# A change to a kernel

A Trainium2 kernel in raw Bass. Each change is traced through the code before it is run; then its result is given, and at the end why.

## The inputs

From the reference program:

~~~python
kernel_name = 'mk_xattn_ffn_d2_seqx_r8_c9b1b0'
~~~

The reference program's inputs, by name, type and shape:

~~~text
x: float32 [4, 512, 128]
ctx_768: float32 [4, 77, 96]
L0_xattn_Wq: float32 [128, 128]
L0_xattn_bq: float32 [128]
L0_xattn_Wk: float32 [96, 128]
L0_xattn_bk: float32 [128]
L0_xattn_Wv: float32 [96, 128]
L0_xattn_bv: float32 [128]
L0_xattn_Wo: float32 [128, 128]
L0_xattn_bo: float32 [128]
L0_ffn_Ws1: float32 [128, 64]
L0_ffn_Ws2: float32 [64, 128]
L0_ffn_W1: float32 [8, 128, 64]
L0_ffn_W2: float32 [8, 64, 128]
L0_ffn_Wr: float32 [128, 8]
L1_xattn_Wq: float32 [128, 128]
L1_xattn_bq: float32 [128]
L1_xattn_Wk: float32 [96, 128]
L1_xattn_bk: float32 [128]
L1_xattn_Wv: float32 [96, 128]
L1_xattn_bv: float32 [128]
L1_ffn_Ws: float32 [128, 8]
L1_ffn_bs: float32 [8]
L1_ffn_W1: float32 [8, 128, 512]
L1_ffn_b1: float32 [8, 512]
L1_ffn_W2: float32 [8, 512, 128]
L1_ffn_b2: float32 [8, 128]
~~~

## The kernel

This version passes the check below. Parts that the changes do not touch are left out, as marked.

~~~python
from contextlib import ExitStack
import numpy as np
import concourse.bass as bass
from concourse import mybir
F32 = mybir.dt.float32
BF16 = mybir.dt.bfloat16
F16 = mybir.dt.float16
I32 = mybir.dt.int32
U16 = mybir.dt.uint16
ALU = mybir.AluOpType
ACT = mybir.ActivationFunctionType
X = mybir.AxisListType.X
P = 128
B, T, D = 4, 512, 128
J = T // P
NT = B * J
NK, DC = 77, 96
H = 16
HD = D // H
HK = H * NK
G = 4
GH = H // G
GK = GH * NK
# ... lines 24 to 29 stand in the diff
FC = F // P
CAP = B * T // E
SH = CAP // P
# ... lines 33 to 39 stand in the diff
FAST, SLOTS = 2, CH
GROUPS = ((0, 0, 1), (0, 1, 2)) + tuple((e, 0, SH) for e in range(1, E))
NG = len(GROUPS)
# ... lines 43 to 51 left out
def constants():
    r = np.arange(P)
    ident = np.eye(P, dtype=np.float32)
    head_mask = (r[:, None] // HD == np.arange(H)[None]).astype(np.float32)
    part_mask = (r[:, None] % GD // HD == np.arange(GH)[None]).astype(np.float32)
    rows = np.arange(GC)[None, :, None] * CW + r[:, None, None]
# ... lines 58 to 63 left out
    before = (same & (r[:, None] % NT < r[None] % NT)).astype(np.float32)
# ... lines 65 to 68 left out
    c16 = np.ascontiguousarray(np.concatenate([ident, prefix, before, ones, same, slots], 1).view(np.uint16)[:, 1::2])
# ... lines 70 to 79 left out
def program(nc, a, out):
    NSTEP = BITS // FAST
    K = 1 << FAST
    with ExitStack() as ctx:
        def sb(name, shape, dt=F32):
            return ctx.enter_context(nc.sbuf_tensor(name, shape, dt))
        def sem(name):
            return ctx.enter_context(nc.semaphore(name))
        gather_rows = nc.dram_tensor("gather_rows", (B * T, ROW), F32).ap()
        psum = ctx.enter_context(nc.psum_tensor("psum", [P, 8, 512], F32))
        bank = [psum[:, i, :] for i in range(8)]
        NV = GC * GD
        c32 = sb("c32", [P, P + H + NV + SH + E + GH + 1])
        ident = c32[:, 0:P]
# ... lines 94 to 97 left out
        part_mask = c32[:, P + H + NV + SH + E:P + H + NV + SH + E + GH]
        level = c32[:, P + H + NV + SH + E + GH:]
        c16 = sb("c16", [P, 5 * P + CAP], BF16)
        neg_head = sb("neg_head", [P, HK], BF16)
        ident16, prefix, before, ones16, same16 = (c16[:, i * P:(i + 1) * P] for i in range(5))
        slots16 = c16[:, 5 * P:5 * P + CAP]
        tile_rows = sb("tile_rows", [P, E], F16)
        bit_steps = sb("bit_steps", [P, (NSTEP + 1) * K], I32)
        w_kv = sb("w_kv", [DC + 1, 4, D])
        w_q = sb("w_q", [P, 3, D])
# ... lines 108 to 115 left out
        b1_rows = sb("b1_rows", [E * FC, P])
        b1 = sb("b1", [P, E * FC])
        b2_rows = sb("b2_rows", [P, E, D])
# ... lines 119 to 121 left out
        ctxT = sb("ctxT", [DC + 1, B, WINDOW])
        kT = sb("kT", [P, B, NK])
# ... lines 124 to 131 stand in the diff
        q_lo = sb("q_lo", [P, 2, T], F16)
        q_stack = sb("q_stack", [P, B, G, T], F16)
        v8 = sb("v8", [P, B, GC, G, GD])
        mrow = sb("mrow", [P, 2, J, H], BF16)
        mT = sb("mT", [P, 2, T], BF16)
# ... lines 137 to 151 left out
        xnT = sb("xnT", [P, 4, T])
# ... lines 153 to 162 left out
        p1T = sb("p1T", [NK, T])
# ... lines 164 to 194 left out
        suspect = sb("suspect", [P, 6])
        scratch = xnT[:, 0, 0:E * NT]
        suspect16 = sb("suspect16", [P, 1], BF16)
# ... lines 198 to 220 stand in the diff
        rows_out = [sem(f"rows_out{b}") for b in range(B)]
# ... lines 222 to 229 stand in the diff
        v_ps_done, v8_done = sem("v_ps_done"), sem("v8_done")
        once_ps_done, once_done = sem("once_ps_done"), sem("once_done")
        var_done = [sem(f"var_done{n}") for n in range(4)]
        rstd_done = [sem(f"rstd_done{n}") for n in range(4)]
        xn_done, row_done, centre_done = sem("xn_done"), sem("row_done"), sem("centre_done")
        xnT_ps_done = [sem(f"xnT_ps_done{n}") for n in range(4)]
        xnT_done = [sem(f"xnT_done{n}") for n in range(4)]
        q_ps_done = sem("q_ps_done")
        s_ps_done, max_done, mT_ps_done, mT_done = sem("s_ps_done"), sem("max_done"), sem("mT_ps_done"), sem("mT_done")
# ... lines 239 to 260 left out
        def units(t):
            return [(t, 0, J, tail1_ps, tail2_ps)] if t < B - 1 else [(t + k, *half) for k, half in enumerate(halves)]
# ... lines 263 to 275 stand in the diff
            return dram[b].rearrange("(p j) d -> p j d", j=J)
        PREFIX = (("fetch", 4), ("rstd0", 2), ("norm0", 1), ("turn0", 1), ("turned0", 1), ("query", 1), ("queried", 1), ("score", 3))
# ... lines 278 to 394 left out
        def run_tile(eng, i):
# ... lines 396 to 399 left out
            if eng is nc.vector:
# ... lines 401 to 430 left out
                for n in range(E + 1):
# ... lines 432 to 434 left out
                    scale = spans["sel"][:, n:n + 1] if n < E else 1.0
# ... lines 436 to 529 left out
        def _(sp):
# ... lines 531 to 535 left out
            sp.dma_start(neg_head[0:H, :].bitcast(U16), a["c_neg"]).then_inc(ld_neg, 16)
            for b in range(2, B):
                sp.dma_start(x[:, b * J:(b + 1) * J, :], tokens(a["x"], b)).then_inc(ld_x[b], 16)
            for n, w in ((1, "L1_xattn_Wq"), (2, "L0_xattn_Wo")):
                sp.dma_start(w_q[:, n, :], a[w]).then_inc(ld_q, 16)
            sp.dma_start(b_q[:, 1:2], a["L1_xattn_bq"].rearrange("(d o) -> d o", o=1)).then_inc(ld_q, 16)
            sp.dma_start(bo_rows[:], a["L0_xattn_bo"].rearrange("(o d) -> o d", o=1).broadcast_to([P, D])).then_inc(ld_bo, 16)
            sp.dma_start(w_s1[:], a["L0_ffn_Ws1"]).then_inc(ld_ffn, 16)
            sp.dma_start(w_s2[:], a["L0_ffn_Ws2"]).then_inc(ld_ffn, 16)
# ... lines 545 to 566 stand in the diff
                    stack_queries(ph + 2)
                if ph == B - 1:
                    for e in range(E):
                        sp.dma_start(w1[:, e, :], a["L1_ffn_W1"][e]).then_inc(ld_w[e], 16)
                        sp.dma_start(w2[:, e, :, :], a["L1_ffn_W2"][e].rearrange("(c p) d -> p c d", p=P)).then_inc(ld_w[e], 16)
                t = ph - 2
                if 0 <= t:
                    sp.wait_ge(res3_done, last_unit(t))
                    sp.dma_start(tokens(out, t), res[:, t * J:(t + 1) * J, :]).then_inc(out_base, 16)
# ... lines 576 to 581 left out
            with sp.If(sp.value_load(flag[0:1, 0:1], min_val=0, max_val=1) > 0):
# ... lines 583 to 585 left out
                sp.wait_ge(turn, TURNS_ALL)
            sp.wait_ge(out_add, 16 * SH * E)
        @block.scalar
        def _(act):
            act.dma_start(ctx_in[:], a["ctx_768"].rearrange("b k c -> k b c")).then_inc(ld_ctx, 16)
# ... lines 591 to 598 stand in the diff
                act.wait_ge(xnT_ps_done[n], u + 1)
                nc.scalar.copy(xnT[:, n, cols], ps[:, cols]).then_inc(xnT_done[n], 1)
            act.wait_ge(ctxT_ps_done, 1)
            act.wait_ge(consts_set, 2)
            for o in range(0, WINDOW, NK):
                n = min(NK, WINDOW - o)
# ... lines 605 to 634 stand in the diff
                nc.scalar.activation(hid[:, cols], ps[1][0:F0, cols], ACT.Relu).then_inc(hid_done, 1)
# ... lines 636 to 655 left out
            for ph in range(B):
                b = ph
                for s in range(SLOTS):
# ... lines 659 to 665 left out
                    nc.scalar.activation(pT[0:n, b % 2, s, :], ST_ps[s % 2][0:n, :], ACT.Exp).then_inc(exp_done, 1)
# ... lines 667 to 670 left out
                    if b == 0 and s == 3:
                        act.wait_ge(once_ps_done, 1)
                        nc.scalar.copy(k1T[:].rearrange("p b k -> p (b k)"), tail2_ps[:, 0:B * NK]).then_inc(once_done, 1)
# ... lines 674 to 696 stand in the diff
                    if t >= 0 and s == 6:
                        copy_T(1, t, tail1_ps[0])
# ... lines 699 to 742 left out
            def experts(again):
                for k, (e, h0, h1) in enumerate(GROUPS):
                    n, rows = again * NG + k, slice(h0 * P, h1 * P)
# ... lines 746 to 749 left out
                    for c in range(FC):
                        act.wait_ge(h_ps_done, n * FC + c + 1)
                        nc.scalar.activation(hg[:, k % 2, c, rows], bank[2 + c][:, rows], ACT.Gelu_apprx_tanh,
                                             bias=b1[:, e * FC + c:e * FC + c + 1]).then_inc(gelu_done, 1)
            def indices(again):
                act.wait_ge(own_base_done, again + 1)
                for e in range(E):
# ... lines 757 to 763 stand in the diff
            with act.If(act.value_load(flag[0:1, 0:1], min_val=0, max_val=1) > 0):
# ... lines 765 to 769 left out
                experts(1)
# ... lines 771 to 779 stand in the diff
            def warm_prep(n):
                for _ in range(n):
                    pe.matmul(prep_ps[:, 2 * P:4 * P], ident16, c16[:, 0:2 * P], start=True, stop=True)
# ... lines 783 to 788 left out
            def transposes(n, b, ps, j0=0, j1=J):
                src = xn if n == 0 else res[:, b * J:(b + 1) * J, :]
                for j in range(j0, j1):
                    ins = pe.transpose(ps[:, j * P:(j + 1) * P], src[:, j, :], ident)
                ins.then_inc(xnT_ps_done[n], 1)
# ... lines 794 to 800 stand in the diff
                    pe.wait_ge(mT_done, b - 1)
                    pe.wait_ge(v8_done, b - 2)
                transposes(0, b, prep_ps)
# ... lines 804 to 834 stand in the diff
                for c in range(GC):
                    o = c * CW % NK
                    ins = pe.matmul(v_ps[:, c * D:(c + 1) * D], ctxT[:, b, o:o + CW], w_kv[:, 1, :], start=True, stop=True)
# ... lines 838 to 843 stand in the diff
                c, g = s // G, s % G
                n, o = chunk_rows(c), c * CW
                pe.matmul(ST_ps[s % 2][0:n, :], k_stack[:, b, g].rearrange("p h k -> p (h k)")[:, o:o + n], q_stack[:, b, g, :],
                          start=True, stop=False)
                pe.matmul(ST_ps[s % 2][0:n, :], neg_head[:, g * GK + o:g * GK + o + n], mT[:, b % 2, :], start=False,
                          stop=True).then_inc(st_ps_done, 1)
            def attend(b, c):
# ... lines 851 to 856 stand in the diff
                        pe.wait_ge(top0_done, b)
# ... lines 858 to 872 left out
            def project(u, j0, j1, ps):
# ... lines 874 to 876 left out
                for j in range(j0, j1):
                    ins = pe.matmul(ps[1][:, j * P:(j + 1) * P], attT[:, j * P:(j + 1) * P], w_q[:, 2, :], start=True, stop=True)
                ins.then_inc(wo_ps_done, 1)
# ... lines 880 to 886 stand in the diff
            def hidden(u, j0, j1, ps):
                cols = slice(j0 * P, j1 * P)
                pe.wait_ge(xnT_done[1], u + 1)
                pe.matmul(ps[1][0:F0, cols], w_c[:, 0:F0], xnT[:, 1, cols], start=True, stop=True).then_inc(hid_ps_done, 1)
# ... lines 891 to 914 left out
            def route1(u, j0, j1, ps):
                pe.wait_ge(xnT_done[3], u + 1)
# ... lines 917 to 922 left out
            pe.wait_ge(ld_c32, 16)
            for b in range(B):
# ... lines 925 to 960 stand in the diff
                    if s == 0:
                        maxima_T(b, J - 1)
# ... lines 963 to 971 left out
                    if b + 2 < B and s == prep_slot(b) + 1:
# ... lines 973 to 994 stand in the diff
                    if b == 0 and s == 5:
                        pe.wait_ge(once_done, 1)
# ... lines 997 to 1011 stand in the diff
                        pe.matmul(tail2_ps[:, 0:F0], centre[:], w_s1[:], start=True, stop=True)
                        for n in range(2):
# ... lines 1014 to 1024 stand in the diff
                        if ph == B - 1:
# ... lines 1026 to 1150 left out
            def experts(again):
                rows_T(again, 0)
                for k, (e, h0, h1) in enumerate(GROUPS):
                    n, rows = again * NG + k, slice(h0 * P, h1 * P)
# ... lines 1155 to 1204 left out
        def _(dve):
            count = [0]
            def settle(ins):
                count[0] += 1
                ins.then_inc(dve_chain, 1)
                dve.wait_ge(dve_chain, count[0])
# ... lines 1211 to 1241 left out
                ln_stats(2, t, rtiles(t), j0, j1)
            def scale1(t, u, j0, j1, ps):
# ... lines 1244 to 1250 stand in the diff
                settle(ins)
                dve.tensor_reduce(m1[:, t % 2, j0:j1], p1[:, j0:j1], X, ALU.min).then_inc(sub1_done, 1)
# ... lines 1253 to 1298 left out
            def ln0_apply(b):
                if b >= 1:
                    dve.wait_ge(xnT_ps_done[0], b)
                dve.wait_ge(rstd_done[0], b + 1)
                for j in range(J):
# ... lines 1304 to 1325 stand in the diff
                    ins = dve.tensor_tensor(v8[0:CW, b, c], v_ps[:, c * D:(c + 1) * D].rearrange("p (g d) -> p g d", g=G),
                                            value_mask[0:CW, c, :].unsqueeze(1).broadcast_to([CW, G, GD]), ALU.mult)
# ... lines 1328 to 1333 left out
            with nc.allow_low_precision("a shift of the exponent that numerator and denominator share"):
                dve.memset(mT[:], 0.0).then_inc(consts_set, 1)
                dve.memset(one_neg[:], -1.0)
                dve.memset(half_neg[:], -0.5).then_inc(half_set, 1)
                dve.memset(ctxT[DC:DC + 1, :, :], 1.0).then_inc(consts_set, 1)
                dve.memset(neg_head[:], 0.0).then_inc(consts_set, 1)
                ln0_stats(0)
                dve.wait_ge(ld_k, 32)
# ... lines 1342 to 1388 stand in the diff
                            ln0_apply(b + 3)
                        if b == 0 and s == 6:
                            dve.wait_ge(ld_q, 48)
                            dve.tensor_scalar(bq_rows[:], ident, 0.0, b_q[:, 1:2], ALU.mult, ALU.add)
                            dve.tensor_scalar(centre[:], ident, 1.0 / P, None, ALU.subtract).then_inc(centre_done, 1)
# ... lines 1394 to 1513 left out
                def experts(again):
                    for k, (e, h0, h1) in enumerate(GROUPS):
# ... lines 1516 to 1523 left out
                        if not again and k == 2:
                            dve.wait_ge(flag_ps_done, 1)
                            dve.tensor_scalar(flag[:], flag_ps, 0.5, None, ALU.is_gt).then_inc(flag_done, 1)
                def suspects():
                    settle(dve.tensor_reduce(suspect[:, 0:1], reach[:], X, ALU.max))
                    settle(dve.tensor_scalar(suspect[:, 0:1], suspect[:, 0:1], 0.98 * CLAMP, None, ALU.is_gt))
                    def any_false(ok, column):
# ... lines 1531 to 1543 stand in the diff
                    settle(dve.tensor_tensor(scratch[:, 0:NT], top0[:, :, 0], top0[:, :, 1], ALU.subtract))
# ... lines 1545 to 1549 left out
                    dve.tensor_reduce(suspect16[:], suspect[:, 0:5], X, ALU.max).then_inc(suspect_done, 1)
                dve.wait_ge(ld_rc, 32)
# ... lines 1552 to 1596 left out
        def _(pool):
            count = [0]
            def settle(ins):
                count[0] += 1
                ins.then_inc(pool_chain, 1)
                pool.wait_ge(pool_chain, count[0])
# ... lines 1603 to 1610 left out
            def rows(t, u, j0=0, j1=J):
# ... lines 1612 to 1619 left out
            def stack_keys(b):
                nc.gpsimd.tensor_tensor(k_stack[:, b], k_parts[:, :, b, :].unsqueeze(2).broadcast_to([P, G, GH, NK]),
                                        part_mask.unsqueeze(1).unsqueeze(3).broadcast_to([P, G, GH, NK]), ALU.mult).then_inc(k_stack_done, 1)
            def residual(b):
                nc.gpsimd.tensor_tensor(res[:, b * J:(b + 1) * J, :], x[:, b * J:(b + 1) * J, :],
                                        bo_rows[:].unsqueeze(1).broadcast_to([P, J, D]), ALU.add).then_inc(res0_done, 1)
            def repeat_share(t):
                pool.wait_ge(prob_done, t + 1)
                if t == 0:
                    pool.wait_ge(o_ps_done, B - 1)
                else:
# ... lines 1631 to 1653 stand in the diff
                    if ph >= 1:
                        stack_keys(ph + 1)
# ... lines 1656 to 1738 left out
~~~

## The check

Each version is built for the chip and then run in the instruction-level simulator with its race detector on. The run must end, and the outputs must be finite and agree with the reference within bounds. A version can fail by a data race, a semaphore race, a deadlock, NaN or inf, wrong values, a read of memory that it has not written, or a refusal by the build. The simulator fills memory that was never written with NaN and refuses most reads of bytes that still belong to an earlier tile. The race detector takes semaphore waits and drains, with what follows from them, as order. Queue order serves between TensorE's matmuls and transposes, except in the row-tile case below; on another engine it does not order a compute instruction's write after an earlier compute instruction's read, whatever the distance. It also counts as data races, when nothing orders them, two engines on one PSUM bank and 32-partition quadrant, reads included; two matmuls from different row tiles of one tiling mode into one bank and quadrant; and two Pool instructions in which different Q7 cores both read or both write the same 16 partitions, the cores being counted from each operand's start partition. A wait on an engine's compute instruction covers its earlier compute instructions. Most reads of SBUF or PSUM bytes last written under another tensor's name are refused, padding included.

## Change 1, to the kernel above

~~~diff
--- before.py
+++ after.py
@@ -24,6 +24,7 @@
 GC = -(-GK // P)
 CW = -(-GK // GC)
 CH = G * GC
+PAIRS = J * G // 2
 WINDOW = max(c * CW % NK for c in range(GC)) + CW
 GD = GH * HD
 E, F = 8, 512
@@ -33,7 +34,7 @@
 F0 = 64
 EPS = 1e-5
 CLAMP = 1e4
-PART_MAX = 256.0
+QUERY_MAX, KEY_MAX = 128.0, 16.0
 ROW = D + E
 BITS = 30
 HEAD_GROUPS = ((0, 6), (6, 6), (12, 4))
@@ -124,8 +125,7 @@
         k1T = sb("k1T", [P, B, NK])
         v1 = sb("v1", [NK, B, D])
         w_k4 = sb("w_k4", [DC + 1, G, 4, GD])
-        w_q4 = sb("w_q4", [P, G, 4, GD])
-        b_q4 = sb("b_q4", [P, G])
+        k_max = sb("k_max", [P, B, GH, NK], F16)
         k_parts = sb("k_parts", [P, G, B, NK], F16)
         k_stack = sb("k_stack", [P, B, G, GH, NK], F16)
         q_hi = sb("q_hi", [P, 2, T], F16)
@@ -198,23 +198,25 @@
         flag = sb("flag", [1, 1], I32)
         hg = pT[:, 1, 0:4, :].rearrange("p a t -> p (a t)").rearrange("p (u c n) -> p u c n", u=2, c=FC)
         y = pT[:, 1, 4:8, :].rearrange("p a t -> p (a t)").rearrange("p (e s n) -> p e s n", e=E, s=SH)
-        bq_parts = p1T[0:1, :].rearrange("o (g r d) -> o g r d", g=G, r=4)
-        S_ps, ST_ps = bank[0:2], bank[2:4]
+        ST_ps = bank[2:4]
         flag_ps = bank[7][0:1, 511:512]
         tail2_ps, tail1_ps, prep_ps = bank[4], bank[5:7], bank[7]
         def logits(ps):
             return ps[:, 0:J * E].rearrange("p (j e) -> p j e", j=J)
         v_ps = prep_ps[0:CW, 0:GC * D]
-        mT_ps = prep_ps[0:H, 0:256].bitcast(BF16)
+        mT_ps = [ps[0:H, 0:256].bitcast(BF16) for ps in [tail2_ps] + [prep_ps] * (B - 1)]
         O_ps, den_ps = tail1_ps
         spread_ps = [bank[0], bank[1], bank[6], bank[4]]
         level_ps = bank[6][:, 0:1]
         rank_ps = [(bank[0][:, 0:P], bank[0][:, P:2 * P]), (bank[1][:, 0:3 * P], bank[2][:, 0:3 * P]), (bank[3], bank[7])]
         row_ps = bank[4][:, 0:SH * E].rearrange("p (h e) -> p h e", h=SH)
-        k4_ps, q4_ps = psum[:, 0:G, 0:B * NK], psum[:, G:2 * G, :]
+        kT_ps = bank[0][:, 0:B * NK]
+        k4_first = tail2_ps[:, 0:G * NK].rearrange("p (g k) -> p g k", g=G)
+        LATER = (B - 1) * NK
+        k4_later = psum[:, 5:7, 0:2 * LATER].rearrange("p u (g n) -> p u g n", g=2)
         ld_x = [sem(f"ld_x{b}") for b in range(B)]
         ld_ctx, ld_c32, ld_c16, ld_kv, ld_q, ld_bo = (sem(n) for n in ("ld_ctx", "ld_c32", "ld_c16", "ld_kv", "ld_q", "ld_bo"))
-        ld_neg, ld_k, ld_q0, ld_bq, ld_bq4, bq_ps_done = (sem(n) for n in ("ld_neg", "ld_k", "ld_q0", "ld_bq", "ld_bq4", "bq_ps_done"))
+        ld_neg, ld_k, ld_q0, ld_bq, kT_ps_done, kT_done = (sem(n) for n in ("ld_neg", "ld_k", "ld_q0", "ld_bq", "kT_ps_done", "kT_done"))
         ld_ffn, ld_rt, ld_rc, ld_b1, ld_b2 = (sem(n) for n in ("ld_ffn", "ld_rt", "ld_rc", "ld_b1", "ld_b2"))
         ld_w = [sem(f"ld_w{e}") for e in range(E)]
         out_base, out_add = sem("out_base"), sem("out_add")
@@ -222,8 +224,8 @@
         got_first, got = sem("got_first"), [sem(f"got{e}") for e in range(E)]
         consts_set, ctxT_ps_done, ctxT_done = sem("consts_set"), sem("ctxT_ps_done"), sem("ctxT_done")
         w_4_done = sem("w_4_done")
-        k4_ps_done, k_hi_done, k_lo_done, k_stack_done = (sem(n) for n in ("k4_ps_done", "k_hi_done", "k_lo_done", "k_stack_done"))
-        q4_ps_done, q4_hi_done, q4_lo_done, b_q4_done = (sem(n) for n in ("q4_ps_done", "q4_hi_done", "q4_lo_done", "b_q4_done"))
+        k4_ps_done, k_hi_done, k_lo_done, k_stack_done, k_max_done = (
+            sem(n) for n in ("k4_ps_done", "k_hi_done", "k_lo_done", "k_stack_done", "k_max_done"))
         q_hi_done, q_lo_done = sem("q_hi_done"), sem("q_lo_done")
         q_stack_low = sem("q_stack_low")
         q_stack_done = [sem(f"q_stack_done{b}") for b in range(B)]
@@ -263,13 +265,15 @@
         def moments(n, t):
             return n if n < 3 else 3 + t % 2
         def stacked(eng, b):
-            eng.wait_ge(q_stack_done[b], 192 if b == 1 else 256)
-            if b == 1:
+            eng.wait_ge(q_stack_done[b], 192 if b == 0 else 256)
+            if b == 0:
                 eng.wait_ge(q_stack_low, 64)
         def prep_slot(b):
             return 4 if b == 0 else 1
         def values_slot(b):
             return 2 if b == 0 else 3
+        def score_bank(b, u):
+            return 2 * (u % 2) if b == 0 else 0
         def last_unit(t):
             return t + len(units(t))
         def tokens(dram, b):
@@ -545,22 +549,23 @@
             sp.dma_start(w_r[:, 0, :], a["L0_ffn_Wr"]).then_inc(ld_rt, 16)
             sp.dma_start(w_r[:, 1, :], a["L1_ffn_Ws"]).then_inc(ld_rt, 16)
             sp.dma_start(bs_rows[:], a["L1_ffn_bs"].rearrange("(o d) -> o d", o=1).broadcast_to([P, E])).then_inc(ld_rt, 16)
-            sp.dma_start(tile_rows[:], a["c_rows"]).then_inc(ld_rc, 16)
-            sp.dma_start(bit_steps[:], a["c_bits"]).then_inc(ld_rc, 16)
-            sp.dma_start(b1_rows[:], a["L1_ffn_b1"].rearrange("e (c p) -> (e c) p", p=P)).then_inc(ld_b1, 16)
-            sp.dma_start(b2_rows[:], a["L1_ffn_b2"].rearrange("(o e) d -> o e d", o=1).broadcast_to([P, E, D])).then_inc(ld_b2, 16)
             for n, (w, bias) in enumerate((("L0_xattn_Wv", "L0_xattn_bv"), ("L1_xattn_Wk", "L1_xattn_bk"), ("L1_xattn_Wv", "L1_xattn_bv"))):
                 sp.dma_start(w_kv[0:DC, n + 1, :], a[w]).then_inc(ld_kv, 16)
                 sp.dma_start(w_kv[DC:DC + 1, n + 1, :], a[bias].rearrange("(o d) -> o d", o=1)).then_inc(ld_kv, 16)
             def stack_queries(b):
                 for r, (part, split) in enumerate(((q_hi, q_hi_done), (q_hi, q_hi_done), (q_lo, q_lo_done), (q_lo, q_lo_done))):
-                    if b == 1 and r >= 2:
+                    if b == 0 and r >= 2:
                         continue
                     if r % 2 == 0:
-                        sp.wait_ge(split, b)
+                        sp.wait_ge(split, b + 1)
                     for g in range(G):
                         sp.dma_start(q_stack[r * GD:(r + 1) * GD, b, g, :],
                                      part[g * GD:(g + 1) * GD, b % 2, :]).then_inc(q_stack_done[b], 16)
+            stack_queries(0)
+            sp.dma_start(tile_rows[:], a["c_rows"]).then_inc(ld_rc, 16)
+            sp.dma_start(bit_steps[:], a["c_bits"]).then_inc(ld_rc, 16)
+            sp.dma_start(b1_rows[:], a["L1_ffn_b1"].rearrange("e (c p) -> (e c) p", p=P)).then_inc(ld_b1, 16)
+            sp.dma_start(b2_rows[:], a["L1_ffn_b2"].rearrange("(o e) d -> o e d", o=1).broadcast_to([P, E, D])).then_inc(ld_b2, 16)
             stack_queries(1)
             for ph in range(B + 2):
                 if ph + 2 < B:
@@ -591,8 +596,6 @@
             act.dma_start(c32[:], a["c_f32"]).then_inc(ld_c32, 16)
             act.dma_start(w_kv[0:DC, 0, :], a["L0_xattn_Wk"]).then_inc(ld_k, 16)
             act.dma_start(w_kv[DC:DC + 1, 0, :], a["L0_xattn_bk"].rearrange("(o d) -> o d", o=1)).then_inc(ld_k, 16)
-            act.dma_start(bq_parts.rearrange("o g r d -> o g (r d)"), a["L0_xattn_bq"].rearrange("(o g d) -> o g d", o=1, g=G).unsqueeze(2).broadcast_to([1, G, 4, GD])
-                          ).then_inc(ld_bq4, 16)
             act.dma_start(b_q[:, 0:1], a["L0_xattn_bq"].rearrange("(d o) -> d o", o=1)).then_inc(ld_bq, 16)
             def copy_T(n, u, ps, j0=0, j1=J):
                 cols = slice(j0 * P, j1 * P)
@@ -605,30 +608,26 @@
                 ins = nc.scalar.copy(ctxT[0:DC, :, o:o + n],
                                      tail1_ps[1][0:DC, 0:B * NK].rearrange("p (b k) -> p b k", b=B)[:, :, 0:n])
             ins.then_inc(ctxT_done, 1)
-            for u in range(2):
-                act.wait_ge(k4_ps_done, u + 1)
-                nc.scalar.activation(k_parts[:, 2 * u:2 * u + 2].rearrange("p g b k -> p g (b k)"), k4_ps[:, 2 * u:2 * u + 2, :], ACT.Copy,
-                                     scale=float(HD) ** -0.5).then_inc(k_hi_done, 1)
-            act.wait_ge(bq_ps_done, 1)
-            nc.scalar.copy(b_q4[:], bank[5][:, 0:G]).then_inc(b_q4_done, 1)
+            act.wait_ge(kT_ps_done, 1)
+            nc.scalar.activation(kT[:].rearrange("p b k -> p (b k)"), kT_ps, ACT.Copy, scale=float(HD) ** -0.5).then_inc(kT_done, 1)
+            act.wait_ge(k4_ps_done, 1)
+            nc.scalar.activation(k_parts[:, :, 0, :], k4_first, ACT.Copy, scale=float(HD) ** -0.5).then_inc(k_hi_done, 1)
             copy_T(0, 0, prep_ps)
-            act.wait_ge(b_q4_done, 1)
-            for u in range(2):
-                act.wait_ge(q4_ps_done, u + 1)
-                for g in (2 * u, 2 * u + 1):
-                    ins = nc.scalar.activation(q_stack[:, 0, g, :], q4_ps[:, g, :], ACT.Identity, bias=b_q4[:, g:g + 1])
-                ins.then_inc(q4_hi_done, 1)
             def q_high(b):
-                act.wait_ge(q_ps_done, b)
-                if b >= 3:
+                act.wait_ge(q_ps_done, b + 1)
+                if b >= 2:
                     stacked(act, b - 2)
                 nc.scalar.activation(q_hi[:, b % 2, :], prep_ps[:, :], ACT.Identity, bias=b_q[:, 0:1]).then_inc(q_hi_done, 1)
-            copy_T(0, 1, prep_ps)
             act.wait_ge(ld_bq, 16)
-            q_high(1)
+            q_high(0)
             act.wait_ge(q_lo_done, 1)
             for g in range(G):
-                act.dma_start(q_stack[2 * GD:3 * GD, 1, g, :], q_lo[g * GD:(g + 1) * GD, 1, :]).then_inc(q_stack_done[1], 16)
+                act.dma_start(q_stack[2 * GD:3 * GD, 0, g, :], q_lo[g * GD:(g + 1) * GD, 0, :]).then_inc(q_stack_done[0], 16)
+            copy_T(0, 1, prep_ps)
+            act.wait_ge(k4_ps_done, 2)
+            nc.scalar.activation(k_parts[:, :, 1:, :].rearrange("p (u g) b k -> p u g (b k)", g=2), k4_later, ACT.Copy,
+                                 scale=float(HD) ** -0.5).then_inc(k_hi_done, 1)
+            q_high(1)
             def hidden(t, u, j0, j1, ps):
                 cols = slice(j0 * P, j1 * P)
                 act.wait_ge(hid_ps_done, u + 1)
@@ -674,23 +673,19 @@
                     if b == 0 and s == 5:
                         act.wait_ge(once_ps_done, 2)
                         nc.scalar.copy(v1[:].rearrange("p b k -> p (b k)"), tail2_ps[0:NK, :]).then_inc(once_done, 1)
-                    if b == 0 and s == 7:
+                    if b == 0 and s == 9:
                         act.wait_ge(once_ps_done, 3)
-                        nc.scalar.activation(kT[:].rearrange("p b k -> p (b k)"), tail2_ps[:, 0:B * NK], ACT.Copy,
-                                             scale=float(HD) ** -0.5).then_inc(once_done, 1)
-                    if b == 0 and s == 9:
-                        act.wait_ge(once_ps_done, 4)
                         nc.scalar.copy(b1[:], tail2_ps[:, 0:E * FC]).then_inc(once_done, 1)
                     if b == 1 and s == 1:
-                        act.wait_ge(once_ps_done, 5)
+                        act.wait_ge(once_ps_done, 4)
                         nc.scalar.copy(w_c[:], tail2_ps[:, 0:F0 + 2 * E])
                         nc.scalar.copy(wq1_T[:], tail2_ps[:, P:2 * P]).then_inc(once_done, 1)
                     if b == 1 and s == 4:
-                        act.wait_ge(once_ps_done, 6)
+                        act.wait_ge(once_ps_done, 5)
                         nc.scalar.activation(key_map[:].rearrange("p b k -> p (b k)"), tail2_ps[:, 0:B * NK], ACT.Copy,
                                              scale=-1.0).then_inc(once_done, 1)
                     if b == 1 and s == 6:
-                        act.wait_ge(once_ps_done, 7)
+                        act.wait_ge(once_ps_done, 6)
                         nc.scalar.activation(key_bias[:].rearrange("p b k -> p (b k)"), tail2_ps[:, 0:B * NK], ACT.Copy,
                                              scale=-1.0).then_inc(once_done, 1)
                     t = ph - 1
@@ -757,7 +752,7 @@
                     ins = nc.scalar.activation(cumx[:, e, :], pre[:], ACT.Identity, bias=own_base[:, e:e + 1], scale=own[:, e:e + 1])
                     if e + 1 in [e1 for _, e1 in INDEX_GROUPS]:
                         ins.then_inc(cumx_done, 1)
-            act.wait_ge(once_done, 4)
+            act.wait_ge(once_done, 3)
             indices(0)
             experts(0)
             act.wait_ge(flag_done, 1)
@@ -771,9 +766,8 @@
         @block.tensor
         def _(pe):
             def warm_head(n):
-                src = k_parts[:].rearrange("p g b k -> p (g b k)")
                 for _ in range(n):
-                    pe.matmul(bank[2][:, :], src[:, 0:P], src[:, 0:4 * P], start=True, stop=True)
+                    pe.matmul(tail2_ps[:, 2 * P:4 * P], ident16, c16[:, 0:2 * P], start=True, stop=True)
             def warm_early(n, b):
                 for _ in range(n):
                     pe.matmul(bank[b][:, :], mT[:, 0, 0:P], mT[:, 0, :], start=True, stop=True)
@@ -794,7 +788,7 @@
             def prep_T(b):
                 pe.wait_ge(xn_done, b + 1)
                 if b == 1:
-                    pe.wait_ge(q4_lo_done, 2)
+                    pe.wait_ge(q_lo_done, 1)
                 if b == 2:
                     pe.wait_ge(v8_done, 1)
                 if b >= 3:
@@ -804,31 +798,27 @@
             def prep_q(b):
                 pe.wait_ge(xnT_done[0], b + 1)
                 pe.matmul(prep_ps[:, :], w_q[:, 0, :], xnT[:, 0, :], start=True, stop=True).then_inc(q_ps_done, 1)
-            def scores(b, j, groups=range(G)):
-                if j == 0 and groups[0] == 0:
-                    if b >= 1:
-                        stacked(pe, b)
-                    if b == 0:
-                        pe.wait_ge(k_lo_done, 2)
-                        warm_head(10)
-                    pe.wait_ge(k_stack_done, b + 1)
-                for g in groups:
-                    u = (b * J + j) * G + g
-                    if b == 0 and j == 0 and g % 2 == 0:
-                        pe.wait_ge(q4_lo_done, g // 2 + 1)
-                    if u >= 2:
-                        if b == 0:
-                            warm_head(1)
-                        pe.wait_ge(max_done, u - 1)
-                    pe.matmul(S_ps[u % 2][:, 0:GK], q_stack[:, b, g, j * P:(j + 1) * P],
-                              k_stack[:, b, g].rearrange("p h k -> p (h k)"), start=True, stop=True).then_inc(s_ps_done, 1)
+            def scores(b, u):
+                if u == 0:
+                    pe.wait_ge(q_hi_done, b + 1)
+                    pe.wait_ge(k_max_done, 1 if b == 0 else 2)
+                if b >= 1:
+                    pe.wait_ge(max_done, b * PAIRS + u)
+                elif u >= 2:
+                    warm_head(3)
+                    pe.wait_ge(max_done, u - 1)
+                j, g0, to = u // 2, u % 2 * 2, score_bank(b, u)
+                for k in range(2):
+                    rows = slice((g0 + k) * GD, (g0 + k + 1) * GD)
+                    pe.matmul(bank[to + k][:, 0:GK], q_hi[rows, b % 2, j * P:(j + 1) * P], k_max[rows, b].rearrange("p h k -> p (h k)"),
+                              start=True, stop=True, tile_position=((g0 + k) * GD, 0)).then_inc(s_ps_done, 1)
             def maxima_T(b, j):
-                pe.wait_ge(max_done, G * (b * J + j + 1))
+                pe.wait_ge(max_done, b * PAIRS + 2 * (j + 1))
                 if j == 0:
-                    if b <= 1:
-                        pe.wait_ge(q_lo_done, b + 1)
+                    if b == 1:
+                        pe.wait_ge(q_lo_done, 3)
                     pe.wait_ge(v8_done, b)
-                ins = pe.transpose(mT_ps[:, j * P:(j + 1) * P], mrow[:, b % 2, j, :], ident16)
+                ins = pe.transpose(mT_ps[b][:, j * P:(j + 1) * P], mrow[:, b % 2, j, :], ident16)
                 if j == J - 1:
                     ins.then_inc(mT_ps_done, 1)
             def values(b):
@@ -838,6 +828,8 @@
                 ins.then_inc(v_ps_done, 1)
             def scores_T(b, s):
                 if s == 0:
+                    stacked(pe, b)
+                    pe.wait_ge(k_stack_done, b + 1)
                     pe.wait_ge(mT_done, b + 1)
                 if b * CH + s >= 2:
                     pe.wait_ge(exp_done, b * CH + s - 1)
@@ -851,6 +843,8 @@
                 pe.wait_ge(exp_done, b * CH + (c + 1) * G)
                 if c == 0:
                     pe.wait_ge(v8_done, b + 1)
+                    if b == 0:
+                        pe.wait_ge(k_lo_done, 2)
                     if b >= 1:
                         warm_prep(4)
                         pe.wait_ge(res2_done, b)
@@ -880,7 +874,7 @@
             def residual_T(n, t, u, ps, j0=0, j1=J):
                 pe.wait_ge((None, res1_done, res2_done, res3_done)[n], u + 1)
                 if n == 2 and t == 0:
-                    pe.wait_ge(once_done, 7)
+                    pe.wait_ge(once_done, 6)
                 elif n == 2 and t < B - 2:
                     pe.wait_ge(sub2_done, t)
                 transposes(n, t, ps, j0, j1)
@@ -925,36 +919,35 @@
                 ins = pe.transpose(tail1_ps[1][0:DC, b * NK:(b + 1) * NK], ctx_in[:, b, :], ident[0:NK, 0:NK])
             ins.then_inc(ctxT_ps_done, 1)
             warm_early(4, 2)
+            def keys_later(u):
+                for g in range(2):
+                    ins = pe.matmul(k4_later[:, u, g, :], w_k4[:, 2 * u + g].rearrange("p r d -> p (r d)"), ctxT[:, 1:, 0:NK], start=True, stop=True)
+                return ins
             pe.wait_ge(ctxT_done, 1)
+            pe.wait_ge(ld_k, 32)
+            pe.matmul(kT_ps, w_kv[:, 0, :], ctxT[:, :, 0:NK], start=True, stop=True).then_inc(kT_ps_done, 1)
             pe.wait_ge(w_4_done, 1)
             for g in range(G):
-                ins = pe.matmul(k4_ps[:, g, :], w_k4[:, g].rearrange("p r d -> p (r d)"), ctxT[:, :, 0:NK], start=True, stop=True)
-                if g % 2:
-                    ins.then_inc(k4_ps_done, 1)
-            pe.wait_ge(ld_bq4, 16)
-            for g in range(G):
-                ins = pe.matmul(bank[5][:, g:g + 1], bq_parts[:, g].rearrange("o r d -> o (r d)"), ident[0:1, 0:1], start=True, stop=True)
-            ins.then_inc(bq_ps_done, 1)
+                ins = pe.matmul(k4_first[:, g, :], w_k4[:, g].rearrange("p r d -> p (r d)"), ctxT[:, 0, 0:NK], start=True, stop=True)
+            ins.then_inc(k4_ps_done, 1)
             prep_T(0)
-            pe.wait_ge(xnT_done[0], 1)
-            pe.wait_ge(w_4_done, 2)
-            for g in range(G):
-                ins = pe.matmul(q4_ps[:, g, :], w_q4[:, g].rearrange("p r d -> p (r d)"), xnT[:, 0, :], start=True, stop=True)
-                if g % 2:
-                    ins.then_inc(q4_ps_done, 1)
-            for j in range(J):
-                scores(0, j)
-                if j == 0:
+            keys_later(0)
+            pe.wait_ge(ld_q0, 16)
+            prep_q(0)
+            keys_later(1).then_inc(k4_ps_done, 1)
+            pe.wait_ge(ld_c16, 16)
+            pe.wait_ge(k_lo_done, 1)
+            for u in range(PAIRS):
+                scores(0, u)
+                if u == 3:
                     prep_T(1)
-                if j == 1:
+                if u == 5:
                     prep_q(1)
-                if j == 2:
-                    pe.wait_ge(ld_c16, 16)
-                if j >= 2:
-                    maxima_T(0, j - 2)
+                if u % 2 == 1 and u >= 5:
+                    maxima_T(0, (u - 5) // 2)
             maxima_T(0, J - 2)
             pe.wait_ge(ld_neg, 16)
-            warm_head(3)
+            warm_head(6)
             for ph in range(B):
                 b = ph
                 for s in range(SLOTS):
@@ -973,22 +966,22 @@
                         prep_q(b + 2)
                     if b + 1 < B:
                         if b == 1 and s == 4:
-                            pe.wait_ge(once_done, 6)
+                            pe.wait_ge(once_done, 5)
                             warm(5, 4)
                         if s >= 4:
-                            scores(b + 1, (s - 4) // 2, range((s % 2) * 2, (s % 2) * 2 + 2))
+                            scores(b + 1, s - 4)
                         if b == 0 and s == 8:
                             maxima_T(1, 0)
                         if s in (6, 8, 10) and (b, s) != (0, 6):
                             maxima_T(b + 1, s // 2 - 3)
                     if s == values_slot(b):
                         if b == 0:
-                            pe.wait_ge(mT_done, 1)
+                            pe.wait_ge(q_lo_done, 2)
                             pe.wait_ge(ld_kv, 96)
                         else:
                             if b + 2 < B:
                                 warm(4, 0)
-                            pe.wait_ge(q_lo_done, min(b + 2, B - 1))
+                            pe.wait_ge(q_lo_done, min(b + 3, B))
                         values(b)
                     if b == 0 and s == 3:
                         pe.matmul(tail2_ps[:, 0:B * NK], w_kv[:, 2, :], ctxT[:, :, 0:NK], start=True, stop=True).then_inc(once_ps_done, 1)
@@ -997,15 +990,12 @@
                         for c in range(B):
                             ins = pe.matmul(tail2_ps[0:NK, c * D:(c + 1) * D], ctxT[:, c, 0:NK], w_kv[:, 3, :], start=True, stop=True)
                         ins.then_inc(once_ps_done, 1)
-                    if b == 0 and s == 7:
+                    if b == 0 and s == 9:
                         pe.wait_ge(once_done, 2)
-                        pe.matmul(tail2_ps[:, 0:B * NK], w_kv[:, 0, :], ctxT[:, :, 0:NK], start=True, stop=True).then_inc(once_ps_done, 1)
-                    if b == 0 and s == 9:
-                        pe.wait_ge(once_done, 3)
                         pe.wait_ge(ld_b1, 16)
                         pe.transpose(tail2_ps[:, 0:E * FC], b1_rows[:], ident[0:E * FC, 0:E * FC]).then_inc(once_ps_done, 1)
                     if b == 1 and s == 0:
-                        pe.wait_ge(once_done, 4)
+                        pe.wait_ge(once_done, 3)
                         pe.wait_ge(centre_done, 1)
                         pe.wait_ge(ld_ffn, 32)
                         pe.wait_ge(ld_rt, 48)
@@ -1014,11 +1004,11 @@
                             pe.matmul(tail2_ps[:, F0 + n * E:F0 + (n + 1) * E], centre[:], w_r[:, n, :], start=True, stop=True)
                         pe.matmul(tail2_ps[:, P:2 * P], w_q[:, 1, :], centre[:], start=True, stop=True).then_inc(once_ps_done, 1)
                     if b == 1 and s == 3:
-                        pe.wait_ge(once_done, 5)
+                        pe.wait_ge(once_done, 4)
                         pe.matmul(tail2_ps[:, 0:B * NK], wq1_T[:], k1T[:].rearrange("p b k -> p (b k)"), start=True,
                                   stop=True).then_inc(once_ps_done, 1)
                     if b == 1 and s == 5:
-                        pe.wait_ge(once_done, 6)
+                        pe.wait_ge(once_done, 5)
                         pe.matmul(tail2_ps[:, 0:B * NK], bq_rows[:], k1T[:].rearrange("p b k -> p (b k)"), start=True,
                                   stop=True).then_inc(once_ps_done, 1)
                     if t >= 0 and s == 5:
@@ -1244,7 +1234,7 @@
                 dve.wait_ge(s1_ps_done, u + 1)
                 dve.wait_ge(rstd_done[2], u + 1)
                 if t == 0:
-                    dve.wait_ge(once_done, 7)
+                    dve.wait_ge(once_done, 6)
                 for j in range(j0, j1):
                     ins = dve.scalar_tensor_tensor(p1[:, j], ps[:, j * NK:(j + 1) * NK], rstd[:, 2, j:j + 1], key_bias[:, t, :],
                                                    ALU.mult, ALU.add)
@@ -1304,22 +1294,27 @@
                     ins = dve.tensor_scalar(xn[:, j, :], x[:, b * J + j, :], mv[:, 0, j, 0:1], rstd[:, 0, j:j + 1], ALU.subtract, ALU.mult)
                 ins.then_inc(xn_done, 1)
             def q_low(b):
-                dve.wait_ge(q_hi_done, b)
-                if b >= 3:
+                dve.wait_ge(q_hi_done, b + 1)
+                if b >= 2:
                     stacked(dve, b - 2)
                 dve.scalar_tensor_tensor(q_lo[:, b % 2, :], prep_ps[:, :], b_q[:, 0:1], q_hi[:, b % 2, :], ALU.add,
                                          ALU.subtract).then_inc(q_lo_done, 1)
-            def maxima(b, j, groups=range(G)):
-                for g in groups:
-                    u = (b * J + j) * G + g
-                    dve.wait_ge(s_ps_done, u + 1)
-                    dve.tensor_reduce(mrow[:, b % 2, j, g * GH:(g + 1) * GH], S_ps[u % 2][:, 0:GK].rearrange("p (h k) -> p h k", h=GH),
-                                      X, ALU.max).then_inc(max_done, 1)
+            def maxima(b, u):
+                dve.wait_ge(s_ps_done, 2 * (b * PAIRS + u + 1))
+                to, h0 = score_bank(b, u), u % 2 * 2 * GH
+                dve.tensor_reduce(mrow[:, b % 2, u // 2, h0:h0 + 2 * GH].rearrange("p (c h) -> p c h", c=2),
+                                  psum[:, to:to + 2, 0:GK].rearrange("p c (h k) -> p c h k", h=GH), X, ALU.max).then_inc(max_done, 1)
             def maxima_out(b):
                 dve.wait_ge(mT_ps_done, b + 1)
-                dve.tensor_copy(mT[0:H, b % 2, :], mT_ps).then_inc(mT_done, 1)
+                dve.tensor_copy(mT[0:H, b % 2, :], mT_ps[b]).then_inc(mT_done, 1)
                 dve.tensor_reduce(reach[:, b:b + 1], mrow[:, b % 2].rearrange("p j h -> p (j h)"), X, ALU.max,
                                   apply_absolute_value=True)
+            def keys_low(b0, b1, ps):
+                dve.wait_ge(k_hi_done, 1 if b0 == 0 else 2)
+                for r in (1, 3):
+                    part = k_parts[r * GD:(r + 1) * GD, :, b0:b1, :].rearrange("p (u g) b k -> p u g (b k)", g=2)
+                    ins = dve.scalar_tensor_tensor(part, ps[r * GD:(r + 1) * GD], float(HD) ** -0.5, part, ALU.mult, ALU.subtract)
+                ins.then_inc(k_lo_done, 1)
             def values_out(b):
                 dve.wait_ge(v_ps_done, b + 1)
                 for c in range(GC):
@@ -1342,47 +1337,33 @@
                 dve.tensor_copy(w_k4[:], w_kv[:, 0, :].rearrange("p (g d) -> p g d", g=G).unsqueeze(2).broadcast_to([DC + 1, G, 4, GD])
                                 ).then_inc(w_4_done, 1)
                 ln0_apply(0)
-                dve.wait_ge(ld_q0, 16)
-                dve.tensor_copy(w_q4[:], w_q[:, 0, :].rearrange("p (g d) -> p g d", g=G).unsqueeze(2).broadcast_to([P, G, 4, GD])
-                                ).then_inc(w_4_done, 1)
                 ln0_stats(1)
-                for u in range(2):
-                    dve.wait_ge(k_hi_done, u + 1)
-                    for r in (1, 3):
-                        part = k_parts[r * GD:(r + 1) * GD, 2 * u:2 * u + 2].rearrange("p g b k -> p g (b k)")
-                        ins = dve.scalar_tensor_tensor(part, k4_ps[r * GD:(r + 1) * GD, 2 * u:2 * u + 2, :], float(HD) ** -0.5, part,
-                                                       ALU.mult, ALU.subtract)
-                    ins.then_inc(k_lo_done, 1)
-                dve.wait_ge(b_q4_done, 1)
-                for u in range(2):
-                    dve.wait_ge(q4_hi_done, u + 1)
-                    for g in (2 * u, 2 * u + 1):
-                        part = q_stack[2 * GD:, 0, g, :]
-                        ins = dve.scalar_tensor_tensor(part, q4_ps[2 * GD:, g, :], b_q4[2 * GD:, g:g + 1], part, ALU.add, ALU.subtract)
-                    ins.then_inc(q4_lo_done, 1)
-                maxima(0, 0)
-                maxima(0, 1)
-                maxima(0, 2)
-                q_low(1)
-                maxima(0, 3)
+                keys_low(0, 1, k4_first.rearrange("p (u g) k -> p u g k", g=2))
+                dve.wait_ge(ld_bq, 16)
+                q_low(0)
+                for u in range(PAIRS):
+                    maxima(0, u)
                 for ph in range(B):
                     b = ph
                     for s in range(SLOTS):
                         if s == 0:
                             maxima_out(b)
                             if b == 0:
+                                q_low(1)
                                 ln0_stats(2)
                                 dve.wait_ge(ld_c32, 16)
                                 dve.memset(low, 0.0)
                                 dve.tensor_scalar(mark[:, 0:1], level, 1.0 / RK, None, ALU.mult).then_inc(mark_done, 1)
                         if b + 1 < B and s >= 4:
-                            maxima(b + 1, (s - 4) // 2, range((s % 2) * 2, (s % 2) * 2 + 2))
+                            maxima(b + 1, s - 4)
                         if b + 2 < B and s == prep_slot(b) + 1:
                             q_low(b + 2)
                         if s == values_slot(b) + 1:
                             values_out(b)
+                        if b == 0 and s == 2:
+                            ln0_apply(2)
                         if b == 0 and s == 3:
-                            ln0_apply(2)
+                            keys_low(1, B, k4_later)
                         if b + 3 < B and s == 6:
                             ln0_stats(b + 3)
                         if b + 3 < B and s == 10:
@@ -1531,13 +1512,14 @@
                         settle(dve.tensor_reduce(suspect[:, column:column + 1], ok, X, ALU.min))
                         settle(dve.tensor_scalar(suspect[:, column:column + 1], suspect[:, column:column + 1], -1.0, 1.0, ALU.mult, ALU.add))
                     settle(dve.tensor_reduce(suspect[:, 1:2], kT[:].rearrange("p b k -> p (b k)"), X, ALU.max, apply_absolute_value=True))
+                    settle(dve.tensor_scalar(suspect[:, 1:2], suspect[:, 1:2], QUERY_MAX / KEY_MAX, None, ALU.mult))
                     settle(dve.tensor_reduce(suspect[:, 5:6], w_q[:, 0, :], X, ALU.max, apply_absolute_value=True))
                     settle(dve.tensor_scalar(suspect[:, 5:6], suspect[:, 5:6], float(D), None, ALU.mult))
                     settle(dve.tensor_tensor(suspect[:, 1:2], suspect[:, 1:2], suspect[:, 5:6], ALU.max))
                     settle(dve.tensor_tensor(suspect[:, 1:2], suspect[:, 1:2], b_q[:, 0:1], ALU.max))
                     settle(dve.tensor_scalar(suspect[:, 5:6], b_q[:, 0:1], -1.0, None, ALU.mult))
                     settle(dve.tensor_tensor(suspect[:, 1:2], suspect[:, 1:2], suspect[:, 5:6], ALU.max))
-                    settle(dve.tensor_scalar(suspect[:, 1:2], suspect[:, 1:2], PART_MAX, None, ALU.is_gt))
+                    settle(dve.tensor_scalar(suspect[:, 1:2], suspect[:, 1:2], QUERY_MAX, None, ALU.is_gt))
                     pr = prob[:].rearrange("p e t -> p (e t)")
                     settle(dve.tensor_tensor(scratch, pr, pr, ALU.is_equal))
                     any_false(scratch, 2)
@@ -1631,23 +1613,31 @@
                     pool.wait_ge(spread_ps_done, t)
                 nc.gpsimd.tensor_copy(rep_rows, xrow[:, t % 2, :, D:ROW].unsqueeze(3).broadcast_to([P, J, E, RK])).then_inc(rep_done, 1)
             pool.wait_ge(half_set, 1)
+            def mask_keys(b0, b1):
+                nc.gpsimd.tensor_tensor(k_max[:, b0:b1], kT[:, b0:b1, :].unsqueeze(2).broadcast_to([P, b1 - b0, GH, NK]),
+                                        part_mask.unsqueeze(1).unsqueeze(3).broadcast_to([P, b1 - b0, GH, NK]), ALU.mult).then_inc(k_max_done, 1)
             ln_rstd(0, 0, 0)
+            pool.wait_ge(ld_c32, 16)
+            pool.wait_ge(kT_done, 1)
+            mask_keys(0, 1)
             ln_rstd(0, 1, 1)
-            pool.wait_ge(k_lo_done, 2)
-            pool.wait_ge(ld_c32, 16)
-            stack_keys(0)
             pool.wait_ge(xnT_ps_done[0], 1)
             pool.wait_ge(rstd_done[0], 2)
             for j in range(J):
                 ins = nc.gpsimd.tensor_scalar(xn[:, j, :], x[:, J + j, :], mv[:, 0, j, 0:1], rstd[:, 0, j:j + 1], ALU.subtract, ALU.mult)
             ins.then_inc(xn_done, 1)
-            stack_keys(1)
             pool.wait_ge(q_lo_done, 1)
             for g in range(G):
-                pool.dma_start(q_stack[3 * GD:, 1, g, :], q_lo[g * GD:(g + 1) * GD, 1, :]).then_inc(q_stack_low, 16)
+                pool.dma_start(q_stack[3 * GD:, 0, g, :], q_lo[g * GD:(g + 1) * GD, 0, :]).then_inc(q_stack_low, 16)
+            pool.wait_ge(k_lo_done, 1)
+            stack_keys(0)
+            mask_keys(1, B)
             ln_rstd(0, 2, 2)
+            pool.wait_ge(xn_done, 3)
             pool.wait_ge(ld_bo, 16)
             residual(0)
+            pool.wait_ge(k_lo_done, 2)
+            stack_keys(1)
             for ph in range(B):
                 if ph + 1 < B:
                     residual(ph + 1)
~~~

### Trace

**Step 1. Hunks in order.**
- Constants: PAIRS = J*G/2 = 8; PART_MAX becomes QUERY_MAX 128 and KEY_MAX 16.
- SBUF: `w_q4`, `b_q4` go (2064 B a partition), `k_max` comes (4*4*77*2 = 2464 B). Net 400 B.
- PSUM views: `S_ps`, `k4_ps`, `q4_ps` go. `mT_ps[0]` lies in bank 4, the others in bank 7. `kT_ps` is bank 0, `k4_first` bank 4, `k4_later` banks 5 and 6.
- Semaphores: kT, k_max added; the q4 ones, `ld_bq4` and `bq_ps_done` removed. `stacked` special case moves from b=1 to b=0; `score_bank` added.
- SP: `stack_queries(0)` added, constant loads moved behind it.
- ACT: kT copy, split key copies, `q_high(0)`, once counts lowered by one.
- PE: row-tiled `scores`, new prologue, waits renumbered.
- DVE: `maxima` in pairs, `keys_low` twice, `ln0_apply(2)` at slot 2, suspect limits.
- Pool: `mask_keys`, reordered prologue, waits on `xn_done` 3 and `k_lo_done`.

**Step 2. Shapes.** GD = 32, GK = 308, GC = 3, CW = 103, CH = 12. Slots 4..11 give u = 0..7, exactly PAIRS. `k4_later` holds 2*231 = 462 of 512 columns and `k4_first` 308, so each matmul stays in a bank. A scores matmul contracts 32 rows starting at 0, 32, 64 or 96, with `tile_position` row equal to the start partition, which the Trainium skill's TensorE page requires. Operands are both F16. The `keys_low` and reduce patterns have at most three free dims.

**Step 3. Are row tiles colliding in a bank?** For b=0, even u puts groups 0,1 in banks 0,1; odd u puts groups 2,3 in banks 2,3. Each bank sees one row tile. u=2 waits `max_done` 1, which is maxima of u=0, the previous user. For b>=1 all u use banks 0,1, so bank 0 sees tile 0 then tile 2. `pe.wait_ge(max_done, b * PAIRS + u)` demands that the immediately preceding maxima be done, and that one waited for both increments, `2 * (b * PAIRS + u + 1)`. At b=1, u=0 the value is 8; at b=3, u=7 it is 31. Each change of tile is separated by a semaphore chain.

**Step 4. Can `s_ps_done` >= 2 be met by the wrong increments?** At b=0, u=0 and u=1 may both be in flight, on four row tiles. The TensorE page says matmuls start and end in program order even when tiles overlap, so the first two increments belong to u=0. That closes it.

**Step 5. Bank 4.** Writers in order: `k4_first`, `warm_head` (columns 256..511), `mT_ps[0]` (columns 0..255), then k1T at slot 3. Readers of `k4_first` are ACT (`k_hi_done`) and DVE (`k_lo_done`); PE waits `k_lo_done` 1 before any `warm_head`. DVE reads mT in `maxima_out(0)` after `mT_ps_done`; the last `warm_head(6)` is issued before the final transpose that increments it. `scores_T(0,0)` waits `mT_done` 1 before slot 3 writes bank 4. `warm_head` reads `c16`, covered by `pe.wait_ge(ld_c16, 16)`.

**Step 6. Banks 0, 5, 6.** ACT reads `kT_ps`; scores(0,0) waits `k_max_done` 1, after Pool's `kT_done`. Bank 6 held the context transposes, read by ACT before `ctxT_done`, on which PE waits. `k4_later` is read by ACT and then by DVE at phase 0 slot 3. The next visible writer is `attend(0,0)`, with `pe.wait_ge(k_lo_done, 2)` added. Banks 2,3: `scores_T(0,0)` follows `mT_done`, hence all maxima.

**Step 7. Bank 7.** q(0) is written after `xnT_done[0]` 1, and read by ACT and DVE; `prep_T(1)` waits `q_lo_done` 1. q(1) is released by `q_lo_done` 2 before values(0). `prep_T(2)` waits `v8_done` 1. q(2) is released by `q_lo_done` 3 in maxima_T(1,0). In phase 1, `prep_T(3)` has `mT_done` 2, and values(1) waits min(4,4) = 4. Phases 2 and 3 have no more queries; values(3) follows `mT_done` 4 at slot 0.

**Step 8. q_hi and q_lo buffers.** For b=0, SP does r=0,1 (8 DMAs, 128) and ACT r=2 (64), making 192; Pool does r=3 on `q_stack_low`, 64. `stacked` waits these. `q_high(2)` overwrites `q_hi[:, 0]`: DMA readers are covered by `stacked(act, 0)`, PE's scores(0) by `q_ps_done` 3, DVE's q_low(0) by `q_lo_done` 1 on ACT. `q_high(3)` has `q_ps_done` 4 from phase 1 slot 2, behind scores(1); `stacked(act,1)` at 256 includes DMAs that waited `q_lo_done` 2. `q_low(2)` and `q_low(3)` have their own `stacked`.

**Step 9. Does the new prologue lock?** PE: kT, k4_first, prep_T(0), keys_later(0), prep_q(0), keys_later(1), wait `k_lo_done` 1. ACT delivers kT, k_hi 1, xnT, q_hi 1 in that order. DVE runs keys_low, then q_low(0), then maxima. Pool needs only kT, statistics and `xnT_ps_done` 1 before it gives `xn_done` 2, which prep_T(1) needs at u=3. ACT's later copies need `q_lo_done` 1 and k4 2, both available. SP's `stack_queries(0)` stands behind the key and value loads, so it delays only tables. Pool's wait on `xn_done` 3 needs DVE slot 2, whose rstd comes from `ln_rstd(0, 2, 2)` before that wait. `k_lo_done` 2 comes at DVE slot 3, needing k_hi 2, which ACT issues before the exponentials. No cycle appears.

**Step 10. Steady state.** PE at slot s waits for the maxima of slot s-1; the old pair of units needed the same. maxima_T(1,1) at slot 8 needs 12, maxima(1,3) of slot 7; (1,2) at slot 10 needs 14, from slot 9. The increments precede their waits.

**Step 11. Once counts.** Increments: k1T 1, v1 2, b1 3, w_c 4, key_map 5, key_bias 6. Visible waits are 1, 2, 3, 4, 5, 5, 6, matching. Waits in left-out lines are not visible.

**Step 12. Same-engine hazards and removed waits.** DVE's removed `ld_q0` wait matters for the suspect read of `w_q`; q_hi_done follows PE's `ld_q0` wait. `kT` reaches DVE through `k_hi_done`, a later ACT instruction. `mrow` slot 0 is rewritten by maxima(2) after the `reach` read; maxima(1) increments, PE waits, and `s_ps_done` returns, which orders it. `mv` rewritten by ln0_stats(2) is behind `mT_ps_done`, after prep_T(1) and `xn_done` 2. The body of `ln0_stats` is left out.

**Step 13. Values.** `k_max` uses the high parts only, so the maximum is slightly off, but it is a shift rounded to bf16 and shared by numerator and denominator. Rows r of k_parts alternate hi, lo, hi, lo against q hi, hi, lo, lo, giving all four products. `mrow` column h0 is 0 or 8, groups in order. The suspect limit is |kT| > 16, scaled by 8 against 128; a false alarm would only take the second path.

**Step 14. Weighing.** No printed line yields a fault. The riskiest access is the row-tiled write to banks 0 and 1 for b>=1, closed by `pe.wait_ge(max_done, b * PAIRS + u)`. Next is `k4_later` under the attention banks, closed by `pe.wait_ge(k_lo_done, 2)`. Residual risk lies in unseen waits and the strictness of the detector over row tiles. The forecast is a pass.

Verdict before the run: it passes the check (chance of passing: 82 in 100).

### Result

The version passed the check. It also gave the right result on a Trainium2 chip.

## Why change 1 passed

A near version failed with a data race:

~~~text
PsumBankConflict: PSUM bank conflict (core 0): PE WRITE(psum) and the earlier DVE READ(psum) both use PSUM bank 4, partitions 32-63, and nothing orders them: the earlier instruction is DVE instruction #27 and engine PE is only synchronized with DVE instructions through #18.
[cut]
~~~

From that version to this one:

~~~diff
--- before.py
+++ after.py
@@ -937,4 +937,5 @@
             keys_later(1).then_inc(k4_ps_done, 1)
             pe.wait_ge(ld_c16, 16)
+            pe.wait_ge(k_lo_done, 1)
             for u in range(PAIRS):
                 scores(0, u)
~~~

Bank 4 is where the near version broke. It holds `k4_first`, which DVE reads in `keys_low(0, 1, ...)`, and the new `warm_head` writes columns 256 to 511 of the same bank, `tail2_ps[:, 2 * P:4 * P]`.

In `scores`, `warm_head(3)` at u = 2 stands before `pe.wait_ge(max_done, u - 1)`. The waits ahead of it in `scores` are `q_hi_done` from ACT and `k_max_done` from Pool. Neither of them, nor any earlier wait of the printed PE prologue, follows the DVE's `keys_low`. The added `pe.wait_ge(k_lo_done, 1)` orders both of its reads, because the second one increments `k_lo_done`.

The near version differs only by that line. Its message gives a PE write in bank 4, partitions 32-63, against DVE read #27, with PE synchronized through #18 only. Partitions 32-63 fit the r = 1 read of `keys_low`. The PE write is likely the first warm-up matmul at u = 2, though the message does not name it. From `max_done` 1 on, later warm-ups were ordered anyway.

The rule comes from the message and the PSUM skill page: a TensorE write and a VectorE read may not share a bank and quadrant unordered, even at disjoint columns. By that page the chip raises `PSUM_COLLISION` when two such accesses meet in time. The near version's chip behaviour: not run.

The trace in hindsight. Step 5 decided it, naming the readers of `k4_first` and the `k_lo_done` wait before any `warm_head`. Its "Writers in order" is loose: from u = 5 on, `warm_head` and the `maxima_T(0, j)` transposes alternate, all on the PE queue.

Step 9 is false or incomplete three times. "Pool needs only kT, statistics and `xnT_ps_done` 1" omits `half_set` and `ld_c32`. "it delays only tables" omits `b1_rows`, `b2_rows`, `stack_queries(1)` and SP's loop with the `w1`, `w2` loads and output stores. "ACT's later copies need `q_lo_done` 1 and k4 2" omits `xnT_ps_done[0]` 2, for which `copy_T(0, 1, prep_ps)` waits. None of these closes a cycle.

Step 11's list of visible `once_done` waits holds only those of PE. It leaves out `act.wait_ge(once_done, 3)` and the DVE's `dve.wait_ge(once_done, 6)`, which match the counts too.

Step 12 leaned on an unseen `ln0_stats`; step 11 named unseen waits; step 13's "would only take the second path" rests partly on left-out lines.

The pass settles, for the simulator, the doubts in step 14 about row tiles and unseen waits; the chip run gave the right result.

To carry over. When warm-up matmuls are moved to another PSUM bank, list every engine still reading that bank and find the wait that precedes the first warm-up, whatever columns it writes.
